# Spacing of the per-row finishing steps among the split products of the second pass

A Trainium2 kernel in raw Bass, reviewed for correctness before it was run.

## The reference

~~~python
import numpy as np
import jax
import jax.numpy as jnp
def _softmax(x, axis=-1):
    return jax.nn.softmax(x, axis=axis)
def _gelu(x):
    return jax.nn.gelu(x, approximate=True)
def _silu(x):
    return jax.nn.silu(x)
def _sigmoid(x):
    return jax.nn.sigmoid(x)
def _layernorm(x, axis=-1, eps=1e-05):
    m = jnp.mean(x, axis=axis, keepdims=True)
    v = jnp.var(x, axis=axis, keepdims=True)
    return (x - m) / jnp.sqrt(v + eps)
def _scatter_add(tgt, idx, src, axis=0):
    return tgt.at[idx].add(src)
def _segment_sum(src, seg, n):
    return jax.ops.segment_sum(src, seg, n)
kernel_name = 'mk_adj_resnorm_d1_adj_r2_01b828'
def setup_inputs(seed: int=0):
    np.random.seed(seed)
    _w = jnp.asarray
    def _rec_inputs():
        import jax
        import jax.numpy as jnp
        _gk = jax.random.key(seed)
        x = -0.0005207 + 1.001 * jax.random.normal(jax.random.fold_in(_gk, 1), (8192, 128), jnp.float32)
        _a = jax.random.bernoulli(jax.random.fold_in(_gk, 2), 0.000488281, (8192, 8192))
        _a = jnp.logical_or(_a, jnp.eye(8192, dtype=bool))
        _af = _a.astype(jnp.float32)
        _af = _af * jax.random.uniform(jax.random.fold_in(_gk, 3), (8192, 8192), jnp.float32, 0.05, 1)
        adj = _af
        return (x, adj)
    x, adj = _rec_inputs()
    def _L0_gnn_setup():
        import jax, jax.numpy as jnp
        import numpy as np
        N, IN_C, OUT_C = (4096, 128, 128)
        key = jax.random.key(seed)
        k1, k2, k3 = jax.random.split(key, 3)
        x = jax.random.normal(k1, (N, IN_C), dtype=jnp.float32)
        adj = jax.random.uniform(k2, (N, N), dtype=jnp.float32)
        limit = float(np.sqrt(6.0 / (IN_C + OUT_C)))
        weight = jax.random.uniform(k3, (IN_C, OUT_C), dtype=jnp.float32, minval=-limit, maxval=limit)
        bias = jnp.zeros((OUT_C,), dtype=jnp.float32)
        return {'x': x, 'adj': adj, 'weight': weight, 'bias': bias}
    _L0_gnn_all = _L0_gnn_setup()
    _L0_gnn_in = {k: v for k, v in _L0_gnn_all.items() if k in ('weight', 'bias')}
    del _L0_gnn_all
    return {'x': x, 'adj': adj, 'L0_gnn_weight': _L0_gnn_in['weight'], 'L0_gnn_bias': _L0_gnn_in['bias']}
def reference(x, adj, L0_gnn_weight, L0_gnn_bias):
    import jax
    import jax.numpy as jnp
    def _L0_gnn_ref(x, adj, weight, bias):
        import jax, jax.numpy as jnp
        import numpy as np
        N, IN_C, OUT_C = (4096, 128, 128)
        deg = jnp.sum(adj, axis=1)
        d = deg ** (-0.5)
        d = jnp.where(jnp.isinf(d), 0.0, d)
        adj_norm = d[:, None] * adj * d[None, :]
        support = x @ weight
        out = adj_norm @ support + bias
        return out
    x = _layernorm(x + _L0_gnn_ref(x, adj, L0_gnn_weight, L0_gnn_bias), axis=-1)
    return x
_drawn_inputs = setup_inputs
def setup_inputs(seed=0):
    import zlib
    import numpy as np
    out = dict(_drawn_inputs(seed))
    spreads = {'L0_gnn_bias': (0.0, 0.1)}
    factors = {}
    for name, (base, spread) in spreads.items():
        noise = np.random.default_rng([zlib.crc32(name.encode()), seed]).standard_normal(out[name].shape)
        drawn = base * np.exp(spread * noise) if base else spread * noise
        out[name] = jnp.asarray(drawn.astype(out[name].dtype))
    for name, factor in factors.items():
        out[name] = (out[name] * factor).astype(out[name].dtype)
    return out
~~~

## The kernel before

This version passed the check below.

~~~python
import concourse.bass as bass
from concourse import mybir
from contextlib import ExitStack
def normalized_adjacency_layernorm(nc, adj_t, x, x_t, weight, bias, parked, out):
    f32 = mybir.dt.float32
    f32r = mybir.dt.float32r
    ALU = mybir.AluOpType
    ACT = mybir.ActivationFunctionType
    P = 128
    N, C = x.shape
    TILE = adj_t.shape[-1]
    KB = TILE // P
    NT = N // TILE
    CELLS = KB * TILE
    EPS = 1e-5
    F32_MAX = 3.4028234e38
    BAND = 3
    RING = 6
    LEAD = 6
    PIECES = 2
    PK = KB // PIECES
    IN_FLIGHT = 3
    BANKS = 6
    SCALED_IN_SLOT = CELLS // (KB * C)
    PIECE_SLOTS = 2 * IN_FLIGHT // PIECES
    OWN, LENT_BY_SCALED = "own", "scaled"
    PLACES = [(0, NT - 1), (OWN, NT), (1, NT - 1), (2, NT - 1), (LENT_BY_SCALED, NT - SCALED_IN_SLOT)]
    assert len(PLACES) == BAND + 2 and PIECE_SLOTS == 3
    def finds_a_place(row, col):
        return col - row == BAND + 1 and col < PLACES[row % (BAND + 2)][1]
    def waiting_columns(row):
        return [j for j in range(NT - 1, row - 1, -1) if j - row <= BAND or finds_a_place(row, j)]
    def load_order(row):
        lead = min(LEAD, row)
        only_summed = [j for j in range(NT - 1, row, -1) if j not in waiting_columns(row)]
        waiting = waiting_columns(row)
        at_once = list(range(row - 1, -1, -1))
        return only_summed + at_once[:lead] + waiting + at_once[lead:]
    def at_once(row):
        return list(range(row - 1, -1, -1))
    def waited_for(col):
        return [i for i in range(col + 1) if col in waiting_columns(i)]
    def held_back(row):
        return 0 if row < 6 else 1 if row < 12 else 2
    FIRST_DONE = min(i for i in range(NT) if len(waiting_columns(i)) == NT - i)
    PARKED = FIRST_DONE
    TURNS = NT + PARKED
    def row_of(turn):
        return turn if turn < NT else NT + PARKED - 1 - turn
    def second_columns(turn):
        row = row_of(turn)
        return [j for j in range(row, NT) if j not in waiting_columns(row)]
    def is_split(turn, col):
        return turn >= NT or (col == NT - 1 and turn >= FIRST_DONE)
    products = []
    for i in range(NT):
        products += [(i, j) for j in at_once(i)]
        products += [(k, i) for k in waited_for(i)]
    for t in range(NT, TURNS):
        products += [(t, j) for j in second_columns(t)]
    plain_no = {p: n for n, p in enumerate([p for p in products if not is_split(*p)])}
    split_products = [p for p in products if is_split(*p)]
    split_no = {p: n for n, p in enumerate(split_products)}
    first_of = {t: [p for p in products if p[0] == t][0] for t in range(TURNS)}
    last_of = {t: [p for p in products if p[0] == t][-1] for t in range(TURNS)}
    band_slot = [RING + d * (d + 1) // 2 for d in range(BAND + 1)]
    FIRST_PLACE = RING + (BAND + 1) * (BAND + 2) // 2
    SLOTS = FIRST_PLACE + len(PLACES)
    factor_no = {j: n for n, j in enumerate(dict.fromkeys(j for _, j in split_products))}
    takes_first = {j: [p for p in split_products if p[1] == j][0] for j in factor_no}
    FACTORS = len(factor_no)
    FACTORS_IN_SLOT = CELLS // (2 * KB * C)
    ADDS = NT - 1 + 2
    def adds_through(row, position):
        return row * ADDS + max(position, 1)
    loads, slot_of, load_count = [], {}, {}
    uses, free_after, last_in_slot = [0] * SLOTS, [(0, 0, 0)] * SLOTS, [None] * SLOTS
    def load(turn, col, slot, adds):
        uses[slot] += 1
        loads.append((turn, col, slot, free_after[slot]))
        slot_of[turn, col], load_count[turn, col] = slot, uses[slot]
        free_after[slot] = (adds, plain_no.get((turn, col), -1) + 1, PIECES * (split_no.get((turn, col), -1) + 1))
        if turn < NT:
            last_in_slot[slot] = (turn, col)
    second_pass = [(t, j) for t in range(NT, TURNS) for j in second_columns(t)]
    second_slots = []
    passing = 0
    for t in range(NT):
        for pos, j in enumerate(load_order(t)):
            if finds_a_place(t, j):
                load(t, j, FIRST_PLACE + t % (BAND + 2), adds_through(t, pos))
            elif 0 <= j - t <= BAND:
                load(t, j, band_slot[j - t] + t % (j - t + 1), adds_through(t, pos))
            else:
                load(t, j, passing % RING, adds_through(t, pos))
                passing += 1
            if j == t:
                for dist in range(NT - t, BAND + 1):
                    second_slots.append(band_slot[dist] + (t - 1 - dist) % (dist + 1))
                    load(*second_pass[len(second_slots) - 1], second_slots[-1], 0)
    second_slots += [slot_of[k, NT - 1] for k in waited_for(NT - 1)]
    for n in range(BAND * (BAND + 1) // 2, len(second_pass)):
        load(*second_pass[n], second_slots[n % len(second_slots)], 0)
    WHOLE, TURN_BACK, RESIDUAL, SQUARES, VARIANCE, SHIFT, STORE = 1, 2, 3, 4, 5, 6, 7
    APART = 3
    last_steps_from = []
    for e in range(NT):
        done = split_no[last_of[FIRST_DONE + e]]
        last_steps_from.append(max(done, last_steps_from[-1] + APART) if e else done)
    def now(step, n):
        return [e for e in range(NT) if last_steps_from[e] + step == n]
    ROUNDS = last_steps_from[-1] + STORE + 1
    with ExitStack() as ctx:
        def sb(name, shape, dt=f32):
            return ctx.enter_context(nc.sbuf_tensor(name, shape, dt))
        def ps(name, shape):
            return ctx.enter_context(nc.psum_tensor(name, shape, f32))
        def sem(name):
            return ctx.enter_context(nc.semaphore(name))
        with nc.sbuf_tensor("scaled_as_tiles", [P, NT // SCALED_IN_SLOT, CELLS], f32) as scaled_as_tiles:
            pass
        scaled = sb("scaled", [P, NT * KB, C])
        sums = sb("sums", [P, CELLS])
        folded = sb("folded", [P, TILE])
        tiles_waiting = sb("tiles_waiting", [P, FIRST_PLACE - RING + 1, CELLS])
        with nc.sbuf_tensor("pieces_as_tiles", [P, PIECE_SLOTS, CELLS], f32) as pieces_as_tiles:
            pass
        tile_hi = sb("tile_hi", [P, IN_FLIGHT, PK * TILE], f32r)
        tile_lo = sb("tile_lo", [P, IN_FLIGHT, PK * TILE], f32r)
        park_out = sb("park_out", [P, TILE])
        xt_in = sb("xt_in", [P, TILE])
        w_in = sb("w_in", [P, C])
        ident = sb("ident", [P, P])
        ones = sb("ones", [P, 1])
        minus_half = sb("minus_half", [P, KB])
        zeros = sb("zeros", [P, KB])
        degree = sb("degree", [P, NT, KB])
        d = sb("d", [P, NT, KB])
        is_inf = sb("is_inf", [P, KB], mybir.dt.int32)
        z_sum = sb("z_sum", [P, 2, KB])
        minus_mean = sb("minus_mean", [P, 2, KB])
        square_sum = sb("square_sum", [P, 2, KB])
        variance = sb("variance", [P, 2, KB])
        rstd = sb("rstd", [P, 2, KB])
        shift = sb("shift", [P, 2, KB])
        z = sums[:, 0:2 * TILE].rearrange("p (b i c) -> p b i c", b=2, c=C)
        x_in = sums[:, 2 * TILE:4 * TILE].rearrange("p (b i c) -> p b i c", b=2, c=C)
        squares = folded.rearrange("p (i c) -> p i c", c=C)
        park_in = xt_in
        bias_in = w_in
        with nc.sbuf_tensor("tiles_passing", [P, RING, CELLS], f32) as tiles_passing:
            pass
        factors = sb("factors", [P, FACTORS, 2, KB, C], f32r)
        whole_t = sb("whole_t", [P, 2, TILE])
        def in_slot(slot):
            if slot < RING:
                return tiles_passing[:, slot, :]
            if slot < FIRST_PLACE:
                return tiles_waiting[:, slot - RING, :]
            place = PLACES[slot - FIRST_PLACE][0]
            if place == OWN:
                return tiles_waiting[:, FIRST_PLACE - RING, :]
            if place == LENT_BY_SCALED:
                return scaled_as_tiles[:, NT // SCALED_IN_SLOT - 1, :]
            return pieces_as_tiles[:, place, :]
        def tile(t, j):
            return in_slot(slot_of[t, j])
        acc = [ps(f"acc{b}", [P, TILE]) for b in range(BANKS)]
        turned = [ps(f"turned{b}", [P, KB, C]) for b in range(2)]
        xw_ps = turned[0]
        degree_ps = turned[1][:, 0, 0:2 * KB].rearrange("p (b k) -> p b k", b=2)
        tile_loaded = [sem(f"tile_loaded{s}") for s in range(SLOTS)]
        xt_loaded = sem("xt_loaded")
        x_loaded = [sem(f"x_loaded{b}") for b in range(2)]
        y_stored = [sem(f"y_stored{b}") for b in range(2)]
        park_stored = sem("park_stored")
        park_loaded = sem("park_loaded")
        weight_loaded = sem("weight_loaded")
        bias_loaded = sem("bias_loaded")
        consts_set = sem("consts_set")
        ident_cleared = sem("ident_cleared")
        ident_ready = sem("ident_ready")
        added = sem("added")
        multiplied = sem("multiplied")
        piece_multiplied = sem("piece_multiplied")
        hi_ready = sem("hi_ready")
        lo_ready = sem("lo_ready")
        factor_hi_ready = sem("factor_hi_ready")
        factor_lo_ready = sem("factor_lo_ready")
        xw_product = sem("xw_product")
        xw_saved = sem("xw_saved")
        degree_product = sem("degree_product")
        degree_saved = sem("degree_saved")
        powered = sem("powered")
        masked = sem("masked")
        d_ready = sem("d_ready")
        scaled_ready = sem("scaled_ready")
        park_ready = sem("park_ready")
        whole_ready = sem("whole_ready")
        turned_back = sem("turned_back")
        xb_ready = sem("xb_ready")
        z_ready = sem("z_ready")
        mean_ready = sem("mean_ready")
        squared = sem("squared")
        variance_ready = sem("variance_ready")
        rstd_ready = sem("rstd_ready")
        shift_ready = sem("shift_ready")
        y_ready = sem("y_ready")
        rows_of = x.rearrange("(t k p) c -> t p k c", k=KB, p=P)
        out_rows = out.rearrange("(t k p) c -> t p k c", k=KB, p=P)
        def wait_loaded(eng, t, j):
            eng.wait_ge(tile_loaded[slot_of[t, j]], 16 * load_count[t, j])
        def wait_product(eng, t, j):
            if is_split(t, j):
                eng.wait_ge(piece_multiplied, PIECES * (split_no[t, j] + 1))
            else:
                eng.wait_ge(multiplied, plain_no[t, j] + 1)
        def wait_factor_memory(eng, j):
            wait_product(eng, *last_in_slot[factor_no[j] // FACTORS_IN_SLOT])
        def brings_factor(t, j):
            return (t, j) == takes_first[j]
        block = ctx.enter_context(nc.Block())
        @block.sync
        def _(sp):
            sp.dma_start(w_in[:, :], weight[:, :]).then_inc(weight_loaded, 16)
            for n, (t, j, slot, (adds, plain, pieces)) in enumerate(loads):
                if t < NT and j == load_order(t)[0]:
                    if t >= 1:
                        sp.wait_ge(xw_product, t)
                    sp.dma_start(xt_in[:, :], x_t[:, t * TILE:(t + 1) * TILE]).then_inc(xt_loaded, 16)
                if adds:
                    sp.wait_ge(added, adds)
                if plain:
                    sp.wait_ge(multiplied, plain)
                if pieces:
                    sp.wait_ge(lo_ready, pieces)
                sp.dma_start(in_slot(slot), adj_t[row_of(t), j]).then_inc(tile_loaded[slot], 16)
        @block.vector
        def _(dve):
            nc.vector.memset(ones[:, :], 1.0)
            nc.vector.memset(minus_half[:, :], -0.5)
            nc.vector.memset(zeros[:, :], 0.0).then_inc(consts_set, 1)
            def degree_guard(i):
                dve.wait_ge(powered, i + 1)
                nc.vector.tensor_scalar(is_inf[:, :], d[:, i, :], F32_MAX, None, ALU.is_gt
                                        ).then_inc(masked, 1)
                dve.wait_ge(masked, i + 1)
                nc.vector.copy_predicated(d[:, i, :], is_inf[:, :], zeros[:, :]).then_inc(d_ready, 1)
            def rest_of_factor(j):
                dve.wait_ge(factor_hi_ready, factor_no[j] + 1)
                wait_factor_memory(dve, j)
                nc.vector.tensor_tensor(factors[:, factor_no[j], 1], scaled[:, j * KB:(j + 1) * KB, :],
                                        factors[:, factor_no[j], 0].bitcast(f32), ALU.subtract
                                        ).then_inc(factor_lo_ready, 1)
            def rest_of_piece(t, j, q):
                m = PIECES * split_no[t, j] + q
                dve.wait_ge(hi_ready, m + 1)
                wait_loaded(dve, t, j)
                if m >= IN_FLIGHT:
                    dve.wait_ge(piece_multiplied, m - IN_FLIGHT + 1)
                span = slice(q * PK * TILE, (q + 1) * PK * TILE)
                nc.vector.tensor_tensor(tile_lo[:, m % IN_FLIGHT, :], tile(t, j)[:, span],
                                        tile_hi[:, m % IN_FLIGHT, :].bitcast(f32), ALU.subtract
                                        ).then_inc(lo_ready, 1)
            for i in range(NT):
                order = load_order(i)
                for pos in range(1, NT):
                    for j in (order[0:2] if pos == 1 else order[pos:pos + 1]):
                        wait_loaded(dve, i, j)
                    before = tile(i, order[0]) if pos == 1 else sums[:, :]
                    if i + pos > 1:
                        dve.wait_ge(added, adds_through(i, pos) - 1)
                    nc.vector.tensor_tensor(sums[:, :], before, tile(i, order[pos]), ALU.add).then_inc(added, 1)
                    if pos == 1 and i >= 1:
                        degree_guard(i - 1)
                dve.wait_ge(added, (i + 1) * ADDS - 2)
                nc.vector.tensor_tensor(sums[:, 0:2 * TILE], sums[:, 0:2 * TILE], sums[:, 2 * TILE:4 * TILE],
                                        ALU.add).then_inc(added, 1)
                dve.wait_ge(added, (i + 1) * ADDS - 1)
                if i >= 1:
                    dve.wait_ge(degree_product, i)
                nc.vector.tensor_tensor(folded[:, :], sums[:, 0:TILE], sums[:, TILE:2 * TILE], ALU.add
                                        ).then_inc(added, 1)
            degree_guard(NT - 1)
            def whole(e):
                t = FIRST_DONE + e
                wait_product(dve, *last_of[t])
                if e >= 2:
                    dve.wait_ge(turned_back, e - 1)
                if t < NT:
                    nc.vector.tensor_copy(whole_t[:, e % 2, :], acc[t % BANKS][:, :]
                                          ).then_inc(whole_ready, 1)
                else:
                    dve.wait_ge(park_loaded, 16 * (t - NT + 1))
                    nc.vector.tensor_tensor(whole_t[:, e % 2, :], acc[t % BANKS][:, :], park_in[:, :], ALU.add
                                            ).then_inc(whole_ready, 1)
            def residual(e):
                b, r = e % 2, row_of(FIRST_DONE + e)
                dve.wait_ge(xb_ready, e + 1)
                dve.wait_ge(turned_back, e + 1)
                if e >= 2:
                    dve.wait_ge(y_stored[b], 16 * (e // 2))
                for k in range(KB):
                    nc.vector.scalar_tensor_tensor(z[:, b, k, :], turned[b][:, k, :], d[:, r, k:k + 1],
                                                   x_in[:, b, k, :], ALU.mult, ALU.add,
                                                   accum_out=z_sum[:, b, k:k + 1]).then_inc(z_ready, 1)
                dve.wait_ge(z_ready, KB * (e + 1))
                nc.vector.tensor_scalar(minus_mean[:, b, :], z_sum[:, b, :], -1.0 / C, None, ALU.mult
                                        ).then_inc(mean_ready, 1)
            def deviation(e):
                b = e % 2
                dve.wait_ge(squared, KB * (e + 1))
                nc.vector.tensor_scalar(variance[:, b, :], square_sum[:, b, :], 1.0 / C, EPS,
                                        ALU.mult, ALU.add).then_inc(variance_ready, 1)
            def mean_shift(e):
                b = e % 2
                dve.wait_ge(rstd_ready, e + 1)
                nc.vector.tensor_tensor(shift[:, b, :], minus_mean[:, b, :], rstd[:, b, :], ALU.mult
                                        ).then_inc(shift_ready, 1)
            for n in range(split_no[FIRST_DONE, NT - 1], ROUNDS):
                if n < len(split_products):
                    t, j = split_products[n]
                    if brings_factor(t, j):
                        rest_of_factor(j)
                    for q in range(PIECES):
                        rest_of_piece(t, j, q)
                for step, do in ((WHOLE, whole), (RESIDUAL, residual), (VARIANCE, deviation),
                                 (SHIFT, mean_shift)):
                    for e in now(step, n):
                        do(e)
        @block.gpsimd
        def _(pool):
            nc.gpsimd.memset(ident[:, :], 0.0).then_inc(ident_cleared, 1)
            pool.wait_ge(ident_cleared, 1)
            nc.gpsimd.affine_select(out=ident[:, :], in_=ident[:, :], compare_op=ALU.not_equal, fill=1.0,
                                    base=0, pattern=[[-1, P]], channel_multiplier=1).then_inc(ident_ready, 1)
            pool.wait_ge(consts_set, 1)
            for i in range(NT):
                pool.wait_ge(degree_saved, i + 1)
                nc.gpsimd.tensor_tensor(d[:, i, :], degree[:, i, :], minus_half[:, :], ALU.pow
                                        ).then_inc(powered, 1)
            pool.wait_ge(bias_loaded, 16)
            for e in range(NT):
                pool.wait_ge(x_loaded[e % 2], 16 * (e // 2 + 1))
                nc.gpsimd.tensor_tensor(x_in[:, e % 2], x_in[:, e % 2],
                                        bias_in[:, None, :].to_broadcast([P, KB, C]), ALU.add
                                        ).then_inc(xb_ready, 1)
                pool.wait_ge(variance_ready, e + 1)
                nc.gpsimd.tensor_tensor(rstd[:, e % 2, :], variance[:, e % 2, :], minus_half[:, :], ALU.pow
                                        ).then_inc(rstd_ready, 1)
        @block.scalar
        def _(act):
            def round_factor(j):
                wait_factor_memory(act, j)
                act.wait_ge(scaled_ready, KB * (j + 1))
                nc.scalar.activation(factors[:, factor_no[j], 0], scaled[:, j * KB:(j + 1) * KB, :], ACT.Copy
                                     ).then_inc(factor_hi_ready, 1)
            def round_piece(t, j, q):
                m = PIECES * split_no[t, j] + q
                wait_loaded(act, t, j)
                if m >= IN_FLIGHT:
                    act.wait_ge(piece_multiplied, m - IN_FLIGHT + 1)
                span = slice(q * PK * TILE, (q + 1) * PK * TILE)
                nc.scalar.activation(tile_hi[:, m % IN_FLIGHT, :], tile(t, j)[:, span], ACT.Copy
                                     ).then_inc(hi_ready, 1)
            def load_rows(e):
                act.dma_start(x_in[:, e % 2], rows_of[row_of(FIRST_DONE + e)]).then_inc(x_loaded[e % 2], 16)
            for i in range(NT):
                act.wait_ge(xw_product, i + 1)
                nc.scalar.activation(scaled[:, i * KB:(i + 1) * KB, :], xw_ps[:, :, :], ACT.Copy
                                     ).then_inc(xw_saved, 1)
                act.wait_ge(degree_product, i + 1)
                nc.scalar.activation(degree[:, i, :], degree_ps[:, i % 2, :], ACT.Copy).then_inc(degree_saved, 1)
                act.wait_ge(d_ready, i + 1)
                act.wait_ge(xw_saved, i + 1)
                for k in range(KB):
                    nc.scalar.activation(scaled[:, i * KB + k, :], scaled[:, i * KB + k, :], ACT.Copy,
                                         scale=d[:, i, k:k + 1]).then_inc(scaled_ready, 1)
                for r in range(FIRST_DONE):
                    if last_of[r] == (r, i):
                        wait_product(act, r, i)
                        if r > 0:
                            act.wait_ge(park_stored, 16 * r)
                        nc.scalar.activation(park_out[:, :], acc[r % BANKS][:, :], ACT.Copy
                                             ).then_inc(park_ready, 1)
                        act.wait_ge(park_ready, r + 1)
                        act.dma_start(parked[r], park_out[:, :]).then_inc(park_stored, 16)
            act.wait_ge(xw_product, NT)
            act.dma_start(bias_in[:, :], bias.rearrange("(a c) -> a c", a=1).to_broadcast([P, C])
                          ).then_inc(bias_loaded, 16)
            act.wait_ge(degree_product, NT)
            load_rows(0)
            load_rows(1)
            def load_parked(t):
                if t == NT:
                    act.wait_ge(park_stored, 16 * PARKED)
                else:
                    act.wait_ge(whole_ready, t - FIRST_DONE)
                act.dma_start(park_in[:, :], parked[row_of(t)]).then_inc(park_loaded, 16)
            def squares_of(e):
                b = e % 2
                act.wait_ge(mean_ready, e + 1)
                for k in range(KB):
                    nc.scalar.activation(squares[:, k, :], z[:, b, k, :], ACT.Square,
                                         bias=minus_mean[:, b, k:k + 1],
                                         accum_out=square_sum[:, b, k:k + 1]).then_inc(squared, 1)
                if e + 2 < NT:
                    load_rows(e + 2)
            def store(e):
                b = e % 2
                act.wait_ge(squared, KB * (e + 1))
                act.wait_ge(shift_ready, e + 1)
                for k in range(KB):
                    nc.scalar.activation(z[:, b, k, :], z[:, b, k, :], ACT.Identity,
                                         bias=shift[:, b, k:k + 1], scale=rstd[:, b, k:k + 1]
                                         ).then_inc(y_ready, 1)
                act.wait_ge(y_ready, KB * (e + 1))
                act.dma_start(out_rows[row_of(FIRST_DONE + e)], z[:, b]).then_inc(y_stored[b], 16)
            load_parked(NT)
            for n in range(split_no[FIRST_DONE, NT - 1], ROUNDS):
                if n < len(split_products):
                    t, j = split_products[n]
                    if brings_factor(t, j):
                        round_factor(j)
                    for q in range(PIECES):
                        round_piece(t, j, q)
                for e in now(SQUARES, n):
                    squares_of(e)
                for e in now(STORE, n):
                    store(e)
                for e in now(WHOLE + 1, n):
                    if NT - FIRST_DONE <= e < NT - 1:
                        load_parked(FIRST_DONE + e + 1)
            for b in range(2):
                act.wait_ge(y_stored[b], 16 * (NT // 2))
        @block.tensor
        def _(pe):
            def xw(i):
                pe.wait_ge(xt_loaded, 16 * (i + 1))
                if i == 0:
                    pe.wait_ge(weight_loaded, 16)
                if i >= 1:
                    pe.wait_ge(xw_saved, i)
                for k in range(KB):
                    last = nc.tensor.matmul(xw_ps[:, k, :], xt_in[:, k * P:(k + 1) * P],
                                            w_in[:, :], start=True, stop=True)
                last.then_inc(xw_product, 1)
            def degrees(i):
                pe.wait_ge(added, (i + 1) * ADDS)
                if i == 0:
                    pe.wait_ge(consts_set, 1)
                if i >= 2:
                    pe.wait_ge(degree_saved, i - 1)
                for m in range(KB):
                    last = nc.tensor.matmul(degree_ps[:, i % 2, m:m + 1], folded[:, m * P:(m + 1) * P],
                                            ones[:, :], start=True, stop=True)
                last.then_inc(degree_product, 1)
            def multiply(t, j):
                first, last = (t, j) == first_of[t], (t, j) == last_of[t]
                if first and t >= BANKS:
                    before = t - BANKS
                    if before < FIRST_DONE:
                        pe.wait_ge(park_ready, before + 1)
                    else:
                        pe.wait_ge(whole_ready, before - FIRST_DONE + 1)
                if is_split(t, j):
                    multiply_split(t, j, first, last)
                    return
                wait_loaded(pe, t, j)
                pe.wait_ge(scaled_ready, KB * (j + 1))
                for k in range(KB):
                    mm = nc.tensor.matmul(acc[t % BANKS][:, :], scaled[:, j * KB + k, :],
                                          tile(t, j)[:, k * TILE:(k + 1) * TILE],
                                          start=(first and k == 0), stop=(last and k == KB - 1))
                mm.then_inc(multiplied, 1)
            def multiply_split(t, j, first, last):
                pe.wait_ge(factor_lo_ready, factor_no[j] + 1)
                bank = acc[t % BANKS][:, :]
                for q in range(PIECES):
                    m = PIECES * split_no[t, j] + q
                    pe.wait_ge(hi_ready, m + 1)
                    for k in range(PK):
                        hi, lo = (factors[:, factor_no[j], part, q * PK + k, :] for part in (0, 1))
                        moving = tile_hi[:, m % IN_FLIGHT, k * TILE:(k + 1) * TILE]
                        nc.tensor.matmul(bank, lo, moving, start=(first and q == 0 and k == 0), stop=False)
                        nc.tensor.matmul(bank, hi, moving, start=False, stop=False)
                    pe.wait_ge(lo_ready, m + 1)
                    for k in range(PK):
                        mm = nc.tensor.matmul(bank, factors[:, factor_no[j], 0, q * PK + k, :],
                                              tile_lo[:, m % IN_FLIGHT, k * TILE:(k + 1) * TILE],
                                              start=False, stop=(last and q == PIECES - 1 and k == PK - 1))
                    mm.then_inc(piece_multiplied, 1)
            def turn_back(e):
                pe.wait_ge(whole_ready, e + 1)
                if e >= 2:
                    pe.wait_ge(z_ready, KB * (e - 1))
                else:
                    pe.wait_ge(xw_saved, NT)
                if e == 0:
                    pe.wait_ge(ident_ready, 1)
                for k in range(KB):
                    last = nc.tensor.transpose(turned[e % 2][:, k, :], whole_t[:, e % 2, k * P:(k + 1) * P],
                                               ident[:, :])
                last.then_inc(turned_back, 1)
            for i in range(NT):
                xw(i)
                early = len(at_once(i)) - held_back(i)
                for j in at_once(i)[:early]:
                    multiply(i, j)
                degrees(i)
                for j in at_once(i)[early:]:
                    multiply(i, j)
                if i < NT - 1:
                    for k in waited_for(i):
                        multiply(k, i)
            for n in range(split_no[FIRST_DONE, NT - 1], ROUNDS):
                if n < len(split_products):
                    multiply(*split_products[n])
                for e in now(TURN_BACK, n):
                    turn_back(e)
def kernel(x, adj, L0_gnn_weight, L0_gnn_bias):
    import numpy as np
    import concourse.bacc as bacc
    from concourse import mybir
    from concourse.bass_utils import run_bass_kernel_spmd
    tile, part = 512, 128
    n, c = x.shape
    nt, kb = n // tile, tile // part
    adj = np.asarray(adj)
    x = np.ascontiguousarray(x)
    adj_t = np.ascontiguousarray(
        adj.reshape(nt, tile, nt, kb, part).transpose(0, 2, 4, 3, 1)).reshape(nt, nt, part, kb * tile)
    arrays = {
        "adj_t": adj_t, "x": x, "x_t": np.ascontiguousarray(x.T),
        "weight": np.ascontiguousarray(L0_gnn_weight), "bias": np.ascontiguousarray(L0_gnn_bias),
    }
    nc = bacc.Bacc("TRN2", target_bir_lowering=False, num_devices=1)
    aps = {name: nc.dram_tensor(name, a.shape, mybir.dt.from_np(a.dtype), kind="ExternalInput").ap()
           for name, a in arrays.items()}
    aps["adj_t"] = aps["adj_t"].rearrange("i j p (k r) -> i j p k r", k=kb)
    parked = nc.dram_tensor("parked", (nt, part, tile), mybir.dt.float32, kind="Internal").ap()
    out = nc.dram_tensor("out", (n, c), mybir.dt.float32, kind="ExternalOutput").ap()
    normalized_adjacency_layernorm(nc, aps["adj_t"], aps["x"], aps["x_t"], aps["weight"], aps["bias"], parked, out)
    result = run_bass_kernel_spmd(nc, [arrays], core_ids=[0])
    return result.results[0]["out"]
~~~

## The change

After the first pass, each finished row block goes through seven steps: evacuation, transpose, residual, squares, variance, shift and store. These steps are placed in rounds among the split adjacency products so that PE, ScalarE, VectorE and GpSimd overlap. The change sets the least distance between two row blocks' finishing sequences to four rounds. Each block's chain of small cross-engine steps then has more time before the next block's begins.

~~~diff
--- before.py
+++ after.py
@@ -101,9 +101,9 @@
     second_slots += [slot_of[k, NT - 1] for k in waited_for(NT - 1)]
     for n in range(BAND * (BAND + 1) // 2, len(second_pass)):
         load(*second_pass[n], second_slots[n % len(second_slots)], 0)
     WHOLE, TURN_BACK, RESIDUAL, SQUARES, VARIANCE, SHIFT, STORE = 1, 2, 3, 4, 5, 6, 7
-    APART = 3
+    APART = 4
     last_steps_from = []
     for e in range(NT):
         done = split_no[last_of[FIRST_DONE + e]]
         last_steps_from.append(max(done, last_steps_from[-1] + APART) if e else done)
~~~

## The check

The check is the build for the chip, then a run in the instruction-level simulator with its race detector on. The run must end, and the outputs must be finite and agree with the reference within bounds. The ways it can end:

A. it passes
B. a data race: two accesses to the same memory (SBUF, PSUM or DRAM) that nothing orders, a PSUM bank conflict among them
C. a semaphore race: a wait that different increments can meet, or an increment or clear that is not ordered with a wait and can change what the wait sees
D. deadlock or hang: instructions wait on each other for ever, whether the build finds the cycle, the simulator stops, or the run times out
E. NaN or inf turns up in an output or on the way
F. wrong values: finite, but they differ from the reference by more than the check allows
G. a read of memory that was never written or still holds another tile's data, or an access out of bounds
H. the build refuses the kernel: no space, an operand or instruction that the hardware rules do not allow, or a check of the builder such as low-precision accumulation
I. the chip stops the program with an error

## The review, before the run

The constant feeds `last_steps_from`, and through it only `now()` and `ROUNDS`. Slots, load order, factors, product order and arithmetic do not depend on it.

**Numbers.** NT=16, FIRST_DONE=11 and TURNS=27, with 72 split products. The last product of block e has split number 0,1,2,3,4,5,8,11,15,20,26,33,41,50,60,71.
- `last_steps_from` was 0,3,6,…,33,41,50,60,71.
- It becomes 0,4,8,…,48,52,60,71.
- ROUNDS stays 71+7+1=79, so the last store at round 78 still runs. Every step of every block occurs exactly once, so semaphore totals are unchanged.

**Highest risk: PSUM bank reuse deadlocks.** Finishing later holds accumulators longer. With `BANKS = 6`, turn 17+e cannot start until `whole(e)` has run, through `pe.wait_ge(whole_ready, before - FIRST_DONE + 1)`. VectorE runs `whole(e)` at the end of round w, after the lo pieces of round w. Piece 2w+1 waits for `piece_multiplied` ≥ 2w-1, which needs the first piece of product w-1. A cycle therefore needs w greater than f, the round of the turn's first product.
- e=0..9 give w = 1,5,9,13,17,21,25,29,33,37.
- Turns 17..26 give f = 6,9,12,16,21,27,34,42,51,61.
- The smallest margin is 3 rounds (9 against 12, 13 against 16). No cycle. Turns 21–26 are never displaced.

**GpSimd order.** Pool does bias add e, then waits for variance e, then does bias add e+1. `residual(e+1)` must therefore come after `deviation(e)` on VectorE. Deviation is at last(e)+5 and the next residual at least at last(e)+7, which is looser than the former +6.

**Other waits.** Each one looks to an earlier round.
- `turn_back` at +2 needs `whole` at +1 and residual(e-2).
- `residual` at +3 needs the transpose at +2 and store(e-2), which is at or before last(e)-1.
- Squares at +4, deviation at +5, shift at +6 and store at +7 each follow the step before.
- `whole(e+1)` now shares a round with `deviation(e)` and precedes it, but waits on nothing from it.

**`park_in`.** `load_parked` for the next block runs at last(e)+2 and waits for `whole_ready`, so the previous read is over. `whole(e+1)` waits for `park_loaded` and comes at least at last(e)+5. Only one load is outstanding on the semaphore.

**Double buffers.**
- `whole_t`: `turned_back, e - 1` orders reuse.
- `turned`: `z_ready, KB * (e - 1)` orders reuse. The first use is ordered after the xw and degree reads by the unchanged waits.
- `z`: `y_stored[b], 16 * (e // 2)` precedes `residual(e)`.
- `x_in`: `load_rows(e + 2)` follows the `mean_ready` wait, and Pool's addition waits for `x_loaded`.
- `minus_mean`, `square_sum`, `variance`, `rstd` and `shift` are reused two blocks later, behind the `y_stored` wait and the VectorE chain.
- `squares` has one buffer. The next `squares_of` follows `mean_ready(e+1)`, itself after `deviation(e)` waited for `squared`. The store's own wait also comes earlier now (+7 against +8).

**PSUM conflicts.** Evacuation reads the old turn's bank. PE cannot write that bank again before `whole_ready`. Between `acc` and `turned` the PSUM skill page's bank rule is respected, as the eight banks are split six for `acc` and two for `turned`.

**Aliased SBUF.** `whole_t` covers the second half of ring slot 5. All plain products precede split product 0 on PE, and `whole(0)` waits for that product. `tile_hi`/`tile_lo` over the lent places, and the `factors` waits, are untouched.

**Semaphores.** `x_loaded`, `y_stored`, `park_loaded` and `tile_loaded` never have two DMAs open at once. The compute semaphores here each have one incrementing engine.

**Numerics and space.** Matmul order, the hi/lo split and allocations are the same as in the passing version.

The place deserving least trust is the bank hold for turns 19 and 20, with 3 rounds to spare.

A 95%, B 1.5%, C 0.5%, D 2%, E 0.2%, F 0.3%, G 0.2%, H 0.2%, I 0.1%.

Forecast: A.

## The result

The version passed the check.

## An earlier try

An earlier version of this change deadlocked:

~~~text
DeadlockException: Deadlock detected!
simulate(): machine quiescent with 25 timeline(s) still parked — deadlock:
  core 0 I-1835: parked on SemWait { wait: SyncWait { sync_type: semaphore, id: 151, ant_name: Some("xb_ready"), wait_mode: sem_ge_imm, wait_value: Some(2), wait_reg: None }, receive_overhead_ns: 11 }
  core 0 I-2684: parked on SemWait { wait: SyncWait { sync_type: semaphore, id: 155, ant_name: Some("variance_ready"), wait_mode: sem_ge_imm, wait_value: Some(1), wait_reg: None }, receive_overhead_ns: 35 }
  core 0 I-2686: parked on DeviceAcquire { device: Engine { engine: Pool, component: WAIT_STAGE }, role: OTHER, parts: DeviceParts { mask: 65535, mode: 0 } }
  core 0 I-2688: parked on DeviceAcquire { device: Engine { engine: Pool, component: WAIT_STAGE }, role: OTHER, parts: DeviceParts { mask: 65535, mode: 0 } }
  core 0 I-2690: parked on DeviceAcquire { device: Engine { engine: Pool, component: WAIT_STAGE }, role: OTHER, parts: DeviceParts { mask: 65535, mode: 0 } }
  core 0 I-2692: parked on DeviceAcquire { device: Engine { engine: Pool, component: WAIT_STAGE }, role: OTHER, parts: DeviceParts { mask: 65535, mode: 0 } }
[cut]
~~~

From that version to this one:

~~~diff
--- before.py
+++ after.py
@@ -102,7 +102,7 @@
     for n in range(BAND * (BAND + 1) // 2, len(second_pass)):
         load(*second_pass[n], second_slots[n % len(second_slots)], 0)
     WHOLE, TURN_BACK, RESIDUAL, SQUARES, VARIANCE, SHIFT, STORE = 1, 2, 3, 4, 5, 6, 7
-    APART = 2
+    APART = 4
     last_steps_from = []
     for e in range(NT):
         done = split_no[last_of[FIRST_DONE + e]]
~~~

## Why

The constant moves only the rounds in which the finishing steps are placed. `last_steps_from` feeds `now()` and `ROUNDS`; slots, product order and arithmetic do not depend on it. The version with `APART = 2` deadlocked, and the versions with 3 and 4 passed, so the question is which step changes its order between 2 and 3.

**The pair that decides it.** Pool runs one loop iteration per block: the bias addition that increments `xb_ready`, then `pool.wait_ge(variance_ready, e + 1)`, then `rstd`. Pool's addition for block 1, which brings `xb_ready` to 2, therefore stands after its wait for `variance_ready` 1. The PSUM page of the Trainium skill says that the VectorE, ScalarE and GpSimd queues are strict FIFO, so Pool cannot pass that wait.

On VectorE, `dve.wait_ge(xb_ready, e + 1)` opens `residual(e)` at `last_steps_from[e]` + 3. The increment of `variance_ready` is in `deviation(e)`, at `last_steps_from[e]` + 5. Inside one round the tuple puts `(RESIDUAL, residual)` before `(VARIANCE, deviation)`.

- **`APART = 2`.** The second entry of `last_steps_from` is 2, so `residual(1)` and `deviation(0)` both fall in round 5, and `residual(1)` comes first. VectorE waits for `xb_ready` 2, which Pool gives only after `variance_ready` 1. VectorE would give that only after passing its own wait. The message shows these two waits: `xb_ready` with `wait_value: Some(2)` and `variance_ready` with `wait_value: Some(1)`.
- **`APART = 3`.** `residual(1)` moves to round 6 and `deviation(0)` stays in round 5, so the increment comes first. This version passed.
- **`APART = 4`.** `residual(1)` is in round 7. Every next residual is at least at `last_steps_from[e]` + 7, two rounds after the deviation it depends on. This version passed too.

**The limit on the other side.** A larger spacing keeps accumulator banks longer. Turn 17+e reuses the bank of turn 11+e and waits through `pe.wait_ge(whole_ready, before - FIRST_DONE + 1)`. VectorE runs `whole(e)` at the end of round `last_steps_from[e]` + 1, after that round's lo pieces, and these wait for earlier pieces to be multiplied (`piece_multiplied, m - IN_FLIGHT + 1`).

For e = 0..3 `whole` is in rounds 1, 5, 9, 13, and the first products of turns 17..20 are in rounds 6, 9, 12, 16. `whole` always comes first, with at least three rounds to spare.

By the same count, `APART = 6` would put `whole(2)` in round 13 against the first product of turn 19 in round 12. VectorE's second lo piece of round 13 needs the first piece of product 12, PE holds product 12 until `whole(2)`, and `whole(2)` stands behind that lo piece. That cycle is not run. At 5 this wait can by count still be met, with `whole(3)` and turn 20 both in round 16; this is also not run.

**The buffers.** Four of them are reused behind waits that do not use `APART`:
- `turned_back, e - 1` for `whole_t`;
- `z_ready, KB * (e - 1)` for `turned`;
- `y_stored[b], 16 * (e // 2)` for `z`;
- `whole_ready, t - FIRST_DONE` before the next load into `park_in`.

The spacing decides whether these waits can be met in each engine's order, and not whether they are there.

**Not settled.** No times are shown, so whether 4 is faster than 3 is open. The message of the earlier try is cut, so 19 of its 25 parked timelines are not seen; the two printed semaphore waits are enough for a cycle.

## On a chip

By the code, this ordering rests on semaphore waits and on each engine's instruction order, so the cycle seen at `APART = 2` does not depend on simulated times and its absence at 4 should carry over. Whether the wider spacing shortens the run on a chip rests on nothing shown.

## The review in hindsight

The forecast was right, and the step that the earlier try bears on is the one under GpSimd order: "Deviation is at last(e)+5 and the next residual at least at last(e)+7". The earlier try confirms this dependency, since at spacing 2 the two steps share a round in the wrong order.

The counts also hold. Working out `last_steps_from` again gives 0, 4, …, 48, 52, 60, 71, and the bank margins come to 3 rounds at turns 19 and 20.

The review named the bank hold as the place of least trust. For a larger spacing that is the side that tightens, so the ranking suits this change, while the try that failed did so on the other side. It did not say at what value either limit is reached: the Pool order needs at least 3, and by count the bank wait fails at 6. That is an omission and no error.

## What to carry to other kernels

When a constant sets the distance between overlapping step chains, look for a limit on both sides: too close, and one chain's wait may come before the other chain's increment on the same engine; too far, and a buffer may be held past its next user. For each wait, write down the round and the place within the round of both the wait and the increment. An engine that serves two steps in one in-order loop, as Pool does here, can tie the chains together even where no buffer is shared.
